# Context-block transposes for batches 1 to 3 moved from TensorE and ScalarE to DMA transposes on the SP queue

A Trainium2 kernel in raw Bass, reviewed for correctness before it was run.

## The reference

~~~python
import numpy as np
import jax
import jax.numpy as jnp
def _softmax(x, axis=-1):
    return jax.nn.softmax(x, axis=axis)
def _gelu(x):
    return jax.nn.gelu(x, approximate=True)
def _silu(x):
    return jax.nn.silu(x)
def _sigmoid(x):
    return jax.nn.sigmoid(x)
def _layernorm(x, axis=-1, eps=1e-05):
    m = jnp.mean(x, axis=axis, keepdims=True)
    v = jnp.var(x, axis=axis, keepdims=True)
    return (x - m) / jnp.sqrt(v + eps)
def _scatter_add(tgt, idx, src, axis=0):
    return tgt.at[idx].add(src)
def _segment_sum(src, seg, n):
    return jax.ops.segment_sum(src, seg, n)
kernel_name = 'mk_xattn_ffn_d1_seqx_r4_e16d03'
def setup_inputs(seed: int=0):
    np.random.seed(seed)
    _w = jnp.asarray
    def _rec_inputs():
        import jax
        import jax.numpy as jnp
        _rk = jax.random.key(seed)
        x = -7.109e-05 + 0.9999 * jax.random.normal(jax.random.fold_in(_rk, 1), (4, 512, 512), jnp.float32)
        _lenS = 512 - jax.random.randint(jax.random.fold_in(_rk, 7), (4,), 0, max(1, 512 // 4) + 1, jnp.int32)
        _lenS2 = 512 - jax.random.randint(jax.random.fold_in(_rk, 8), (4,), 0, max(1, 512 // 4) + 1, jnp.int32)
        _ctx_2048P = jax.random.normal(jax.random.fold_in(_rk, 11), (4, 16, 512), jnp.float32)
        _ctx_2048c = jax.random.dirichlet(jax.random.fold_in(_rk, 511), 0.3 * jnp.ones((16,), jnp.float32), (4, 512))
        _ctx_2048t = jnp.einsum('bsk,bkd->bsd', _ctx_2048c, _ctx_2048P)
        _ctx_2048t = _ctx_2048t * jax.lax.rsqrt(jnp.mean(jnp.square(_ctx_2048t)) + 1e-12) * 0.953939
        ctx_2048 = -3.05549e-07 + 0.0199987 * (_ctx_2048t + 0.3 * jax.random.normal(jax.random.fold_in(_rk, 611), (4, 512, 512), jnp.float32))
        return (x, ctx_2048)
    x, ctx_2048 = _rec_inputs()
    def _L0_xattn_setup():
        import jax, jax.numpy as jnp
        import numpy as np
        FP8_MAX = 448.0
        ACT_EPS = 0.0001
        W_EPS = 1e-06
        BLK = 128
        def quant_dequant_act_1x128(x):
            E, M, K = x.shape
            xb = x.reshape(E, M, K // BLK, BLK)
            amax = jnp.max(jnp.abs(xb), axis=-1, keepdims=True)
            safe = jnp.maximum(amax, ACT_EPS)
            q = (xb * (FP8_MAX / safe)).astype(jnp.float8_e4m3fn)
            return (q.astype(jnp.float32) * (safe / FP8_MAX)).reshape(E, M, K)
        def quant_dequant_weight_128x128(w):
            E, N, K = w.shape
            wb = w.reshape(E, N // BLK, BLK, K // BLK, BLK)
            amax = jnp.max(jnp.abs(wb), axis=(2, 4), keepdims=True)
            safe = jnp.maximum(amax, W_EPS)
            q = (wb * (FP8_MAX / safe)).astype(jnp.float8_e4m3fn)
            return (q.astype(jnp.float32) * (safe / FP8_MAX)).reshape(E, N, K)
        key = jax.random.key(seed)
        kx, kw = jax.random.split(key)
        E, M, K, N = (8, 1024, 512, 512)
        x = jax.random.normal(kx, (E, M, K), dtype=jnp.float32)
        weight = jax.random.normal(kw, (E, N, K), dtype=jnp.float32) * 0.02
        return {'x': x, 'weight': weight}
    _L0_xattn_all = _L0_xattn_setup()
    _L0_xattn_in = {k: v for k, v in _L0_xattn_all.items() if k in ()}
    del _L0_xattn_all
    def _L0_ffn_setup():
        import jax, jax.numpy as jnp
        import numpy as np
        H = 512
        I = 256
        K = 8
        E = 128
        TOPK = 4
        EPS = 1e-08
        key = jax.random.key(seed)
        ks = jax.random.split(key, 10)
        s = 0.02
        return {'x': jax.random.normal(ks[0], (4, 512, H), jnp.float32), 'w_router': jax.random.normal(ks[1], (H, E), jnp.float32) * s, 'w_gate': jax.random.normal(ks[2], (H, K * I), jnp.float32) * s, 'w_up': jax.random.normal(ks[3], (H, K * I), jnp.float32) * s, 'w_down': jax.random.normal(ks[4], (I, H), jnp.float32) * s, 'amplitudes': jax.random.normal(ks[5], (E, K, 2), jnp.float32) * 0.1, 'expert_scale': jnp.ones((E,), jnp.float32), 'shared_w_gate': jax.random.normal(ks[6], (H, 2 * I), jnp.float32) * s, 'shared_w_up': jax.random.normal(ks[7], (H, 2 * I), jnp.float32) * s, 'shared_w_down': jax.random.normal(ks[8], (2 * I, H), jnp.float32) * s}
    _L0_ffn_all = _L0_ffn_setup()
    _L0_ffn_in = {k: v for k, v in _L0_ffn_all.items() if k in ('w_router', 'w_gate', 'w_up', 'w_down', 'amplitudes', 'expert_scale', 'shared_w_gate', 'shared_w_up', 'shared_w_down')}
    del _L0_ffn_all
    return {'x': x, 'ctx_2048': ctx_2048, 'L0_ffn_w_router': _L0_ffn_in['w_router'], 'L0_ffn_w_gate': _L0_ffn_in['w_gate'], 'L0_ffn_w_up': _L0_ffn_in['w_up'], 'L0_ffn_w_down': _L0_ffn_in['w_down'], 'L0_ffn_amplitudes': _L0_ffn_in['amplitudes'], 'L0_ffn_expert_scale': _L0_ffn_in['expert_scale'], 'L0_ffn_shared_w_gate': _L0_ffn_in['shared_w_gate'], 'L0_ffn_shared_w_up': _L0_ffn_in['shared_w_up'], 'L0_ffn_shared_w_down': _L0_ffn_in['shared_w_down']}
def reference(x, ctx_2048, L0_ffn_w_router, L0_ffn_w_gate, L0_ffn_w_up, L0_ffn_w_down, L0_ffn_amplitudes, L0_ffn_expert_scale, L0_ffn_shared_w_gate, L0_ffn_shared_w_up, L0_ffn_shared_w_down):
    import jax
    import jax.numpy as jnp
    def _L0_xattn_ref(x, weight):
        import jax, jax.numpy as jnp
        import numpy as np
        FP8_MAX = 448.0
        ACT_EPS = 0.0001
        W_EPS = 1e-06
        BLK = 128
        def quant_dequant_act_1x128(x):
            E, M, K = x.shape
            xb = x.reshape(E, M, K // BLK, BLK)
            amax = jnp.max(jnp.abs(xb), axis=-1, keepdims=True)
            safe = jnp.maximum(amax, ACT_EPS)
            q = (xb * (FP8_MAX / safe)).astype(jnp.float8_e4m3fn)
            return (q.astype(jnp.float32) * (safe / FP8_MAX)).reshape(E, M, K)
        def quant_dequant_weight_128x128(w):
            E, N, K = w.shape
            wb = w.reshape(E, N // BLK, BLK, K // BLK, BLK)
            amax = jnp.max(jnp.abs(wb), axis=(2, 4), keepdims=True)
            safe = jnp.maximum(amax, W_EPS)
            q = (wb * (FP8_MAX / safe)).astype(jnp.float8_e4m3fn)
            return (q.astype(jnp.float32) * (safe / FP8_MAX)).reshape(E, N, K)
        xq = quant_dequant_act_1x128(x)
        wq = quant_dequant_weight_128x128(weight)
        return jnp.einsum('emk,enk->emn', xq, wq)
    def _L0_ffn_ref(x, w_router, w_gate, w_up, w_down, amplitudes, expert_scale, shared_w_gate, shared_w_up, shared_w_down):
        import jax, jax.numpy as jnp
        import numpy as np
        H = 512
        I = 256
        K = 8
        E = 128
        TOPK = 4
        EPS = 1e-08
        B, S, _ = x.shape
        T = B * S
        xt = x.reshape(T, H)
        probs = jax.nn.softmax(xt @ w_router, axis=-1)
        topk_p, topk_idx = jax.lax.top_k(probs, TOPK)
        topk_w = topk_p / (jnp.sum(topk_p, axis=-1, keepdims=True) + EPS)
        gate = (xt @ w_gate).reshape(T, K, I)
        up = (xt @ w_up).reshape(T, K, I)
        basis = jax.nn.silu(gate) * up
        p = amplitudes[..., 0] ** 2 + amplitudes[..., 1] ** 2
        mix = p / (jnp.sum(p, axis=-1, keepdims=True) + EPS)
        mix_sel = mix[topk_idx]
        mixed = jnp.einsum('tek,tki->tei', mix_sel, basis)
        down = jnp.einsum('tei,ih->teh', mixed, w_down)
        coeff = topk_w * expert_scale[topk_idx]
        out = jnp.einsum('teh,te->th', down, coeff)
        shared = jax.nn.silu(xt @ shared_w_gate) * (xt @ shared_w_up) @ shared_w_down
        out = out + shared
        return out.reshape(B, S, H)
    x = x + _L0_xattn_ref(_layernorm(x, axis=-1), ctx_2048)
    x = x + _L0_ffn_ref(_layernorm(x, axis=-1), L0_ffn_w_router, L0_ffn_w_gate, L0_ffn_w_up, L0_ffn_w_down, L0_ffn_amplitudes, L0_ffn_expert_scale, L0_ffn_shared_w_gate, L0_ffn_shared_w_up, L0_ffn_shared_w_down)
    return x
_drawn_inputs = setup_inputs
def setup_inputs(seed=0):
    import zlib
    import numpy as np
    out = dict(_drawn_inputs(seed))
    spreads = {'L0_ffn_expert_scale': (1.0, 0.6)}
    factors = {'L0_ffn_w_router': 8.0,
     'L0_ffn_w_gate': 4.639,
     'L0_ffn_w_up': 4.542,
     'L0_ffn_w_down': 4.53,
     'L0_ffn_amplitudes': 8.0,
     'L0_ffn_shared_w_gate': 2.759,
     'L0_ffn_shared_w_up': 2.702,
     'L0_ffn_shared_w_down': 2.705}
    for name, (base, spread) in spreads.items():
        noise = np.random.default_rng([zlib.crc32(name.encode()), seed]).standard_normal(out[name].shape)
        drawn = base * np.exp(spread * noise) if base else spread * noise
        out[name] = jnp.asarray(drawn.astype(out[name].dtype))
    for name, factor in factors.items():
        out[name] = (out[name] * factor).astype(out[name].dtype)
    return out
~~~

## The kernel before

This version passed the check below.

Parts that the change does not touch are left out, as marked.

~~~python
from contextlib import ExitStack
import concourse.bass as bass
from concourse import mybir
ALU = mybir.AluOpType
ACT = mybir.ActivationFunctionType
AX = mybir.AxisListType
F32 = mybir.dt.float32
F16 = mybir.dt.float16
BF16 = mybir.dt.bfloat16
U32 = mybir.dt.uint32
I32 = mybir.dt.int32
ABSMAX = bass.bass_isa.ReduceOp.absmax
P = 128
EXPONENT = 0x7F800000
FP8_MAX = 448.0
FP8_TINY = 2.0 ** -6
ROUND = 1.5 * 2.0 ** 20
ACT_EPS = 1e-4
W_EPS = 1e-6
LN_EPS = 1e-5
TOP_EPS = 1e-8
LN_GAIN = 2.0 ** 10
TO_2_14 = 2.0 ** -14
SMALLEST = 1e-30
# ... lines 25 to 39 left out
def build(nc, x, ctx, w_router, w_gate, w_up, w_down, amplitudes, expert_scale,
          s_gate, s_up, s_down, out):
    B, S, D = x.shape
    E = w_router.shape[1]
    I = w_down.shape[0]
    K = w_gate.shape[1] // I
    TOPK = 4
    KC = D // P
    NB = S // P
    TILES = B * NB
    CW = 512
    KPC = CW // I
    PAIRS = K // KPC
    IS = s_gate.shape[1]
    HW = I + IS
    HC = HW // P
    CHUNKS = 2 + 2 * (PAIRS + 1)
    DOWN = CHUNKS - 1
    GROUPS = [(0, 3)] + [(n, min(n + 2, CHUNKS)) for n in range(3, CHUNKS, 2)]
    assert IS == CW and D == CW and E == P and NB == 4 and KPC == 2 and KC == 4
    SLOT = {1: 0, 2: 1, 3: 2, 4: 3, 5: 5, 6: 6, 7: 4, 8: 0, 9: 1, 10: 2, DOWN: 3}
    ORDER = list(range(DOWN)) + [DOWN]
    LENT = {9: 5, 10: 6}
# ... lines 63 to 69 left out
    with ExitStack() as stack:
        def sb(name, shape, dt=F32):
            return stack.enter_context(nc.sbuf_tensor(name, shape, dt))
        def sem(name):
            return stack.enter_context(nc.semaphore(name))
# ... lines 75 to 166 left out
        def bank(name):
            return stack.enter_context(nc.psum_tensor(name, [P, 512], F32))
# ... lines 169 to 173 left out
        SIDE = HW // 2
# ... lines 175 to 180 left out
        consts = sem("consts")
        passed_dve = sem("passed_dve")
        mix_step = sem("mix_step")
        lane_flipped, lane_spread = sem("lane_flipped"), sem("lane_spread")
        w_summed, w_lane, w_hi_done, w_ready = sem("w_summed"), sem("w_lane"), sem("w_hi_done"), sem("w_ready")
        up_back_done = sem("up_back_done")
        ctx_maxed, ctx_lane = sem("ctx_maxed"), sem("ctx_lane")
        ctx_scaled_dve, ctx_scaled_act, ctx_scaled_pool = sem("ctx_scaled_dve"), sem("ctx_scaled_act"), sem("ctx_scaled_pool")
        ctx_mask, ctx_round_dve, ctx_round_pool = sem("ctx_mask"), sem("ctx_round_dve"), sem("ctx_round_pool")
        turned0, kept0, turned1, kept1 = sem("turned0"), sem("kept0"), sem("turned1"), sem("kept1")
        hT_in = [sem("hT_hi_in"), sem("hT_lo_in")]
        xT_in = sem("xT_in")
        zT_in = [sem("zT_hi_in"), sem("zT_lo_in")]
        y_done, y2_done = sem("y_done"), sem("y2_done")
        shared_abs = sem("shared_abs")
        stat_step, rstd_done = sem("stat_step"), sem("rstd_done")
        xq_step, x_round = sem("xq_step"), sem("x_round")
        att_full, att_step = sem("att_full"), sem("att_step")
        ln_step, rstd2_done = sem("ln_step"), sem("rstd2_done")
        z_hi_done, z_lo_done = sem("z_hi_done"), sem("z_lo_done")
        logit_full, top_step, exp_done = sem("logit_full"), sem("top_step"), sem("exp_done")
        weight_turned, weightT_kept = sem("weight_turned"), sem("weightT_kept")
        coef_full, coef_done = sem("coef_full"), sem("coef_done")
        gate_full, up_full, silu_done = sem("gate_full"), sem("up_full"), sem("silu_done")
        up_read, mix_acc = sem("up_read"), sem("mix_acc")
# ... lines 206 to 209 left out
        CTX_LANE, CTX_MASKS, CTX_ROUNDS = 4, 2, 2
        STAT_STEPS, RSTD_STEPS, XQ_STEPS, X_ROUNDS, ATT_STEPS, LN_STEPS = 4, 2, 7, 2, 16, 4
        TOP_STEPS, HID_STEPS, W_LANE, MIX_STEPS, MIX_ACC = 10, 6, 6, 6, 2 * PAIRS - 1
        HI, LO = 0, 1
        def lanes():
            out = [("ctx", 0)] + [("w", g) for g in range(len(GROUPS))]
            return out + [("ctx", b) for b in range(1, B)]
        LANES = lanes()
        def ctx_turns(t):
            j, b = t % NB, t // NB
            c = (b + 1) * NB
            if b + 1 >= B:
                return [], []
            if j == 1 and b > 0:
                return [], [c, c + 1]
            if j == 2:
                return ([], [c + 2, c + 3]) if b > 0 else ([c, c + 1], [c + 2, c + 3])
            return [], []
        def ctx_lanes_in(t):
            return t % NB == 0 and t > 0 and t // NB + 1 < B
        def uses0():
            out = [("ctx", c) for c in range(NB)] + [("z", 0), ("weight", 0), ("coef", 0), ("z", 1), ("weight", 1)]
            for t in range(1, TILES):
                front = t + 1 < TILES
                early, late = ctx_turns(t)
                if t % NB == 2 and t > 2:
                    early, late = late[:1], late[1:]
                out += [("coef", t)] + [("ctx", c) for c in early]
                out += [("ctx", c) for c in late] + [("weight", t + 1)] * front
            return out
        def uses1():
            def lane(what, i):
                return [("flip_" + what, i), ("spread_" + what, i)]
            out = lane("ctx", 0) + lane("w", 0) + [("x", 0)] + lane("w", 1) + [("x", 1)]
            out += lane("w", 2) + lane("w", 3) + [("z", 1)] + lane("w", 4) + lane("w", 5)
            for t in range(1, TILES):
                front, first = t + 1 < TILES, lane("ctx", 1) if t == 1 else []
                out += [("x", 2)] * (t == 1) + first
                if ctx_lanes_in(t):
                    out += lane("ctx", t // NB + 1)
            return out
        USES = [uses0(), uses1()]
        TURNS = [[use for use in uses if use[0] in ("ctx", "x", "z")] for uses in USES]
        def turn_of(bank, kind, i):
            return TURNS[bank].index((kind, i))
        def use(t, p):
# ... lines 256 to 258 left out
        def w_part(h, n):
            if n == 0:
                return wr[h][:].rearrange("p c w -> p (c w)")
            if n == DOWN:
                return wd[h][:].rearrange("p c w -> p (c w)")
            return wgu[:, n - 1, h].rearrange("p c w -> p (c w)")
        def w_staged(n):
            width = KC * E if n == 0 else HC * D if n == DOWN else KC * CW
            return y_out[:, 1, :] if n == 0 else stage[SLOT[n]][:, 0:width]
        def wait_scale(eng, n):
            group = [first <= n < end for first, end in GROUPS].index(True)
# ... lines 270 to 272 left out
        def wait_staged(eng, n):
            if n == 0:
                eng.wait_ge(router_in, 16)
            else:
                eng.wait_ge(stage_in[SLOT[n]], 16 * slot_uses(n) + (16 if n == DOWN else 0))
        def wait_first_tile(eng, n):
            p = (n - 1) // 2 - 1
            eng.wait_ge((gate_full, up_full)[(n - 1) % 2], use(0, p) + 1)
        def wait_ctx_rounded(eng, c):
            if c in (2, 3):
                eng.wait_ge(ctx_round_dve, CTX_ROUNDS * (c - 1))
            else:
                eng.wait_ge(ctx_round_pool, CTX_ROUNDS * (c + 1 if c < 2 else c - 1))
        def wait_z_turned(eng, t, h):
            if t >= 2:
                eng.wait_ge(zT_in[h], 16 * (t - 1))
            else:
                eng.wait_ge((turned0, turned1)[h], turn_of(h, "z", t) + 1)
        block = stack.enter_context(nc.Block())
        @block.sync
        def _(sp):
# ... lines 294 to 302 left out
            def load_chunk(n):
# ... lines 304 to 307 left out
                if slot_before(n):
                    wait_ready(sp, slot_before(n))
                    wait_first_tile(sp, slot_before(n))
                elif SLOT[n] == 4:
                    for c in (1, 3):
                        wait_ctx_rounded(sp, c)
                slot = stage[SLOT[n]]
                def put(dst0, src):
                    kc = src.shape[0] // P
                    w = src.shape[1]
                    sp.dma_start(slot[:, dst0:dst0 + kc * w].rearrange("p (c w) -> p c w", c=kc),
                                 src.rearrange("(c p) w -> p c w", p=P)).then_inc(stage_in[SLOT[n]], 16)
                if n == DOWN:
                    put(0, w_down)
                    put(I // P * D, s_down)
                else:
                    src = (s_gate, s_up) if n <= 2 else (w_gate, w_up)
                    col = 0 if n <= 2 else (n - 3) // 2 * CW
                    put(0, src[(n - 1) % 2][:, col:col + CW])
            def turn_h(s):
                wait_at(sp, down_full, s)
                sp.wait_ge(h_hi_done, s + 1)
                sp.dma_start_transpose(hT[HI][:], hs[HI][:]).then_inc(hT_in[HI], 16)
                sp.wait_ge(hid_step, HID_STEPS * (s + 1))
                sp.dma_start_transpose(hT[LO][:], hs[LO][:]).then_inc(hT_in[LO], 16)
            def turn_z(t):
                sp.wait_ge(up_full, use(t - 2, PAIRS - 1) + 1)
                sp.wait_ge(z_hi_done, t)
                sp.dma_start_transpose(zT[HI][:, t % 2], z[HI][:]).then_inc(zT_in[HI], 16)
                sp.wait_ge(z_lo_done, t)
                sp.dma_start_transpose(zT[LO][:, t % 2], z[LO][:]).then_inc(zT_in[LO], 16)
            def turn_x(t):
                sp.wait_ge(att_full, KC * t)
                sp.wait_ge(x_round, X_ROUNDS * (t + 1))
                sp.dma_start_transpose(x_qT[:], x_q[:]).then_inc(xT_in, 16)
            def store(s):
                sp.wait_ge(down_read, s + 1)
                sp.dma_start(out_t[s * P:(s + 1) * P, :], y_out[:, s % 2, :]).then_inc(stored[s % 2], 16)
            load_ctx(0, 0)
            load_x(0)
            for k in range(1, NB):
                load_ctx(0, k)
            load_chunk(0)
            load_chunk(1)
            sp.dma_start(amp[:], amplitudes).then_inc(small_in, 16)
            sp.dma_start(escale[:], expert_scale.rearrange("(e o) -> e o", o=1)).then_inc(small_in, 16)
            load_chunk(2)
            load_x(1)
            for n in (3, 4, 5, 6):
                load_chunk(n)
            load_x(2)
            for n in (7, 8, 9, 10, DOWN):
                load_chunk(n)
            wait_ready(sp, 7)
            wait_first_tile(sp, 7)
            for t in range(TILES):
                j, b = t % NB, t // NB
                if j == 0 and b + 1 < B:
                    for k in range(NB):
                        load_ctx(b + 1, k)
                if 3 <= t + 2 < TILES:
                    load_x(t + 2)
                if t >= 1:
                    turn_h(t - 1)
                if t == 2:
                    store(0)
                if t >= 2:
                    store(t - 1)
                if 2 <= t + 1 < TILES:
                    turn_z(t + 1)
                if 3 <= t + 2 < TILES:
                    turn_x(t + 2)
            turn_h(TILES - 1)
            store(TILES - 1)
            sp.wait_ge(stored[0], 16 * (TILES // 2))
            sp.wait_ge(stored[1], 16 * (TILES // 2))
        @block.gpsimd
        def _(pool):
            nc.gpsimd.memset(minus_half[:], -0.5).then_inc(made, 1)
            nc.gpsimd.iota(iota_i[:], [[1, P]], base=0, channel_multiplier=0).then_inc(made, 1)
            nc.gpsimd.memset(ones[:], 1.0).then_inc(made, 1)
            nc.gpsimd.memset(ident32[:], 0.0).then_inc(made, 1)
            pool.wait_ge(made, 4)
            nc.gpsimd.affine_select(out=ident32[:], in_=ident32[:], compare_op=ALU.not_equal, fill=1.0,
                                    base=0, pattern=[[-1, P]], channel_multiplier=1).then_inc(made, 1)
            nc.gpsimd.tensor_tensor(rstd[:], ones[:, 0:1], minus_half[:], ALU.pow).then_inc(made, 1)
            def scale_ctx(c):
                pool.wait_ge(ctx_lane, CTX_LANE * (c // NB + 1))
                k = c % NB
                c4 = lambda a: a.rearrange("p (c n) -> p c n", c=KC)
                nc.gpsimd.tensor_tensor(c4(ctx_in[:, k]), c4(ctx_in[:, k]),
                                        ctx_mul[:, k].unsqueeze(2).to_broadcast([P, KC, P]), ALU.mult
                                        ).then_inc(ctx_scaled_pool, 1)
            def round_ctx(c):
                k = c % NB
                ch = Chain(pool, ctx_round_pool, CTX_ROUNDS, c if c < 2 else c - 2)
                pool.wait_ge(ctx_mask, CTX_MASKS * (c + 1))
                ch.did(nc.gpsimd.tensor_tensor(ctx_in[:, k], ctx_in[:, k], ctx_m[:, k % 2], ALU.add))
                ch.sync()
                if c >= 2:
                    pool.wait_ge(turned0, turn_of(HI, "ctx", c - 2) + 1)
                ch.did(nc.gpsimd.tensor_tensor(ctx_q[:, k % 2], ctx_in[:, k], ctx_m[:, k % 2], ALU.subtract))
                ch.end()
            def rstd_of(t):
                pool.wait_ge(stat_step, STAT_STEPS * (t + 1))
                nc.gpsimd.tensor_tensor(rstd[:], var[:], minus_half[:], ALU.pow).then_inc(rstd_done, 1)
            def round_x(t):
                ch = Chain(pool, x_round, X_ROUNDS, t)
                pool.wait_ge(xq_step, XQ_STEPS * (t + 1))
                ch.did(nc.gpsimd.tensor_tensor(x_v[:], x_v[:], x_m[:], ALU.add))
                ch.sync()
                if t >= 1:
                    if t >= 4:
                        pool.wait_ge(xT_in, 16 * (t - 3))
                    else:
                        pool.wait_ge(turned1, turn_of(LO, "x", t - 1) + 1)
                ch.did(nc.gpsimd.tensor_tensor(x_q[:], x_v[:], x_m[:], ALU.subtract))
                ch.end()
            def rstd2_of(t):
                ch = Chain(pool, rstd2_done, RSTD_STEPS, t)
                pool.wait_ge(ln_step, LN_STEPS * t + 4)
                ch.did(nc.gpsimd.tensor_tensor(gain2[:], var2[:], minus_half[:], ALU.pow))
                ch.sync()
                ch.did(nc.gpsimd.tensor_tensor(shift2[:], neg_mean2[:], gain2[:], ALU.mult))
                ch.end()
            def mix_parts(t, p):
                pool.wait_ge(up_read, use(t, p) + 1)
                mixed = hid[:, t % 2, 0:I]
                one, two = part[:, p % 2, 0:I], part[:, p % 2, I:CW]
                done = MIX_ACC * t + max(2 * p - 1, 0)
                if p == 0:
                    wait_at(pool, hid_step, HID_STEPS * (t - 1))
                    nc.gpsimd.tensor_tensor(mixed, one, two, ALU.add).then_inc(mix_acc, 1)
                    return
                pool.wait_ge(mix_acc, done)
                nc.gpsimd.tensor_tensor(mixed, mixed, one, ALU.add).then_inc(mix_acc, 1)
                pool.wait_ge(mix_acc, done + 1)
                nc.gpsimd.tensor_tensor(mixed, mixed, two, ALU.add).then_inc(mix_acc, 1)
            pool.wait_ge(made, 6)
            rstd_of(0)
            round_ctx(0)
# ... lines 449 to 459 left out
            for t in range(1, TILES):
# ... lines 461 to 477 left out
                for c in late[:1]:
                    if t % NB == 1 or b == 0:
                        round_ctx(c)
                for c in late[1:]:
                    round_ctx(c)
                mix_parts(t, 1)
# ... lines 484 to 488 left out
        def _(act):
            def sum_w(n):
                wait_staged(act, n)
                if n in LENT:
                    wait_ready(act, LENT[n])
                    wait_first_tile(act, LENT[n])
                nc.scalar.activation(w_part(0, n).bitcast(BF16), w_staged(n), ACT.Abs,
                                     accum_out=w_max[:, n:n + 1]).then_inc(w_summed, 1)
            def scale_ctx(c):
                k = c % NB
                act.wait_ge(ctx_lane, CTX_LANE * (c // NB + 1))
                for kc in range(KC):
                    part_k = ctx_in[:, k, kc * P:(kc + 1) * P]
                    ins = nc.scalar.activation(part_k, part_k, ACT.Copy, scale=ctx_mul[:, k, kc:kc + 1])
                ins.then_inc(ctx_scaled_act, 1)
            def split_w(n):
                wait_scale(act, n)
                nc.scalar.activation(w_part(0, n), w_staged(n), ACT.Copy, scale=w_scale[:, n:n + 1]
                                     ).then_inc(w_hi_done, 1)
            def keep_ctx(c):
                b, k = c // NB, c % NB
                act.wait_ge(turned0, turn_of(HI, "ctx", c) + 1)
                if c == NB:
                    wait_ready(act, DOWN)
                nc.scalar.copy(ctx_qT[:, b, :, k * P:(k + 1) * P],
                               turned[0].bitcast(BF16)[:, 0:KC * P].rearrange("p (c n) -> p c n", c=KC)
                               ).then_inc(kept0, 1)
            def norm1(t):
                act.wait_ge(rstd_done, t + 1)
                wait_at(act, xq_step, XQ_STEPS * (t - 1) + 5)
                nc.scalar.activation(y[:], x_in[:, t % 2, :], ACT.Identity, bias=neg_mean[:]).then_inc(y_done, 1)
                act.wait_ge(y_done, 2 * t + 1)
                nc.scalar.activation(y[:], y[:], ACT.Copy, scale=rstd[:]).then_inc(y_done, 1)
            def keep_x(t):
                act.wait_ge(turned1, turn_of(LO, "x", t) + 1)
                wait_at(act, att_full, KC * t)
                nc.scalar.copy(x_qT[:].rearrange("p c n -> p (c n)"), turned[1].bitcast(BF16)[:, 0:KC * P]
                               ).then_inc(kept1, 1)
            def norm2(t):
                act.wait_ge(rstd2_done, RSTD_STEPS * (t + 1))
                if t == 1:
                    act.wait_ge(turned0, turn_of(HI, "z", 0) + 1)
                elif t > 1:
                    act.wait_ge(z_lo_done, t - 1)
                nc.scalar.activation(y2[:], x2[:, t % 3, :], ACT.Identity, bias=shift2[:], scale=gain2[:]
                                     ).then_inc(y2_done, 1)
                if t == 0:
                    return
                if t >= 2:
                    wait_z_turned(act, t - 1, HI)
                nc.scalar.activation(z[0][:], x2[:, t % 3, :], ACT.Identity, bias=shift2[:], scale=gain2[:]
                                     ).then_inc(z_hi_done, 1)
            def keep_z32():
                act.wait_ge(turned0, turn_of(HI, "z", 0) + 1)
                nc.scalar.copy(z32T.rearrange("p c n -> p (c n)"), turn_ps[0][:]).then_inc(kept0, 1)
            def keep_z(t):
                for h, full, kept in ((HI, turned0, kept0), (LO, turned1, kept1)):
                    act.wait_ge(full, turn_of(h, "z", t) + 1)
                    nc.scalar.copy(zT[h][:, t % 2].rearrange("p c n -> p (c n)"), turned[h][:, 0:KC * P]
                                   ).then_inc(kept, 1)
            def exps(t):
                nc.scalar.preload_act_table(ACT.Exp)
                act.wait_ge(top_step, TOP_STEPS * t + 4)
                nc.scalar.activation(prob[:], logit[:], ACT.Exp, bias=neg_max[:], accum_out=prob_sum[:]
                                     ).then_inc(exp_done, 1)
                nc.scalar.preload_act_table(ACT.Silu)
            def keep_weight(t):
                act.wait_ge(weight_turned, t + 1)
                wait_at(act, coef_full, t)
                nc.scalar.copy(weightT[:], turn_ps[0][:, side]).then_inc(weightT_kept, 1)
            def silus(t, p):
                k = use(t, p)
                act.wait_ge(gate_full, k + 1)
                wait_at(act, up_read, k - 1)
                n = chunk(p)
                nc.scalar.activation(silu[:, k % 2, :], gate_ps[k % 2][:], ACT.Silu,
                                     scale=w_back[:, n:n + 1] if t else 1.0 / LN_GAIN
                                     ).then_inc(silu_done, 1)
            def abs_shared(t):
                act.wait_ge(up_read, use(t, -1) + 1)
                nc.scalar.activation(hid_abs[:], hid[:, t % 2, I:HW], ACT.Abs,
                                     accum_out=shared_sum[:, t % 2:t % 2 + 1]).then_inc(shared_abs, 1)
            def h_hi(t):
                act.wait_ge(hid_step, HID_STEPS * t + 5)
                wait_at(act, hT_in[HI], 16 * t)
                nc.scalar.activation(hs[0][:], hid[:, t % 2, :], ACT.Copy, scale=hid_scale[:]
                                     ).then_inc(h_hi_done, 1)
# ... lines 576 to 610 left out
            split_w(7)
            keep_z(1)
            silus(0, 1)
            sum_w(9)
            silus(0, 2)
            sum_w(10)
            sum_w(DOWN)
            exps(1)
            split_w(8)
            silus(0, 3)
            for t in range(1, TILES):
                front, ahead = t + 1 < TILES, t + 2 < TILES
                early, late = ctx_turns(t)
                if t == 1:
                    keep_x(2)
                silus(t, -1)
                keep_weight(t)
                h_hi(t - 1)
                if t == 1:
                    split_w(9)
                silus(t, 0)
                if t == 1:
                    split_w(10)
                abs_shared(t)
                if front:
                    norm2(t + 1)
                if ahead:
                    norm1(t + 2)
                if t % NB == 2 and t > 2:
                    for c in late[:1]:
                        keep_ctx(c)
                silus(t, 1)
                if t == 1:
                    split_w(DOWN)
                for c in early[:1]:
                    keep_ctx(c)
                for c in late[:1]:
                    if t % NB == 1:
                        keep_ctx(c)
                for c in late[1:]:
                    if t % NB == 2 and t > 2:
                        keep_ctx(c)
                silus(t, 2)
                for c in early[1:]:
                    keep_ctx(c)
                for c in late[1:]:
                    if t % NB == 1:
                        keep_ctx(c)
                if front:
                    exps(t + 1)
                if t == 1:
                    scale_ctx(NB)
                    scale_ctx(NB + 1)
                if t == 2:
                    keep_ctx(late[0])
                silus(t, 3)
                if t == 2:
                    keep_ctx(late[1])
                if t == 1:
                    scale_ctx(NB + 2)
                    scale_ctx(NB + 3)
            h_hi(TILES - 1)
        @block.tensor
        def _(pe):
            HI_LO = ((0, 0), (0, 1), (1, 0))
            def bank_free(bank, kind, i):
                at = USES[bank].index((kind, i))
                if at == 0:
                    return
                was, n = USES[bank][at - 1]
                if was == "weight":
                    pe.wait_ge(weightT_kept, n + 1)
                elif was == "coef":
                    pe.wait_ge(coef_done, n + 1)
                elif was == "flip_ctx":
                    pe.wait_ge(ctx_lane, CTX_LANE * n + 1)
                elif was == "spread_ctx":
                    pe.wait_ge(ctx_lane, CTX_LANE * n + 3)
                elif was == "flip_w":
                    pe.wait_ge(w_lane, W_LANE * n + 1)
                elif was == "spread_w":
                    pe.wait_ge(w_lane, W_LANE * (n + 1))
                else:
                    pe.wait_ge((kept0, kept1)[bank], turn_of(bank, was, n) + 1)
            def flip_ctx(b):
                pe.wait_ge(ctx_maxed, NB * (b + 1))
# ... lines 697 to 710 left out
            def spread_w(g):
# ... lines 712 to 715 left out
                nc.tensor.matmul(turn_ps[1][:, SIDE:SIDE + n], ones[0:n, :], lane_diag[0:n, 0:n], start=True, stop=True
                                 ).then_inc(lane_spread, 1)
            def turn_ctx(c):
                wait_ctx_rounded(pe, c)
                bank_free(HI, "ctx", c)
                ps = turned[0].bitcast(BF16)
                for kc in range(KC):
                    cols = slice(kc * P, (kc + 1) * P)
                    mm = nc.tensor.transpose(ps[:, cols], ctx_q[:, c % 2, cols], identb[:])
                mm.then_inc(turned0, 1)
            def turn_x(t):
                pe.wait_ge(x_round, X_ROUNDS * (t + 1))
                bank_free(LO, "x", t)
                ps = turned[1].bitcast(BF16)
                for kc in range(KC):
                    mm = nc.tensor.transpose(ps[:, kc * P:(kc + 1) * P], x_q[:, kc * P:(kc + 1) * P], identb[:])
                mm.then_inc(turned1, 1)
            def attend(t, kc):
                if kc == 0:
                    if t >= 3:
                        pe.wait_ge(xT_in, 16 * (t - 2))
                    else:
                        pe.wait_ge(kept1, turn_of(LO, "x", t) + 1)
                    pe.wait_ge(kept0, turn_of(HI, "ctx", t // NB * NB + NB - 1) + 1)
                    wait_at(pe, down_read, t - 2)
                elif kc == 1:
                    wait_at(pe, top_step, TOP_STEPS * (t - 1) + 1 if t else 0)
                else:
                    pe.wait_ge(att_step, ATT_STEPS * t + (kc - 1) * NB)
                ps = (even_ps, odd_ps)[kc % 2]
                nc.tensor.matmul(ps[:], x_qT[:, kc, :], ctx_qT[:, t // NB, kc, :], start=True, stop=True
                                 ).then_inc(att_full, 1)
            def turn_z32():
                pe.wait_ge(y2_done, 1)
                bank_free(HI, "z", 0)
                for kc in range(KC):
                    mm = nc.tensor.transpose(turn_ps[0][:, kc * P:(kc + 1) * P], y2[:, kc * P:(kc + 1) * P], ident32[:])
                mm.then_inc(turned0, 1)
            def route32():
                pe.wait_ge(kept0, turn_of(HI, "z", 0) + 1)
                wait_staged(pe, 0)
                pe.wait_ge(att_step, ATT_STEPS)
# ... lines 758 to 761 left out
            def pair32(p, between={}):
                k, n = use(0, p), chunk(p)
                for i, (ps, full) in enumerate(((gate_ps[k % 2], gate_full), (up_ps[k % 2], up_full))):
                    for kc in range(KC):
                        if KC * i + kc in between:
                            between[KC * i + kc]()
                        if kc == 0:
                            pe.wait_ge(kept0, turn_of(HI, "z", 0) + 1)
                            wait_staged(pe, n + i)
                            wait_at(pe, (silu_done, up_read)[i], k - 1)
# ... lines 772 to 785 left out
            def route(t):
                if t >= 2:
                    pe.wait_ge(zT_in[HI], 16 * (t - 1))
                    pe.wait_ge(zT_in[LO], 16 * (t - 1))
                else:
                    pe.wait_ge(kept0, turn_of(HI, "z", t) + 1)
                    pe.wait_ge(kept1, turn_of(LO, "z", t) + 1)
                if t == 1:
                    wait_ready(pe, 0)
# ... lines 795 to 801 left out
                mm.then_inc(logit_full, 1)
            def pair(t, p, between={}):
                k, n = use(t, p), chunk(p)
                for i, (ps, full) in enumerate(((gate_ps[k % 2], gate_full), (up_ps[k % 2], up_full))):
# ... lines 806 to 818 left out
            def turn_weight(t):
                pe.wait_ge(top_step, TOP_STEPS * (t + 1) - 2)
                bank_free(HI, "weight", t)
                nc.tensor.transpose(turn_ps[0][:, side], weight[:], ident32[:]).then_inc(weight_turned, 1)
            def coefs(t):
                pe.wait_ge(weightT_kept, t + 1)
# ... lines 825 to 829 left out
            def down(t):
                if t == 0:
                    wait_ready(pe, DOWN)
                if t + 2 < TILES:
                    pe.wait_ge(att_step, ATT_STEPS * (t + 2) + 3 * NB)
# ... lines 835 to 848 left out
            spread_ctx(0)
            turn_ctx(0)
            flip_w(0)
            spread_w(0)
            turn_ctx(1)
            turn_ctx(2)
            turn_x(0)
            turn_ctx(3)
            for kc in range(KC):
                attend(0, kc)
            turn_z32()
            route32()
            pair32(-1, {1: lambda: flip_w(1), 4: lambda: spread_w(1), 6: lambda: [turn_x(1), attend(1, 0)]})
            pair32(0, {2: lambda: [attend(1, 1), flip_w(2)], 4: lambda: spread_w(2), 5: lambda: attend(1, 2),
                       7: lambda: [turn_weight(0), attend(1, 3)]})
            pair32(1, {2: lambda: coefs(0), 5: lambda: flip_w(3), 7: lambda: spread_w(3)})
            pair32(2, {5: lambda: [turn_z(1, HI), turn_z(1, LO)]})
            pair32(3, {0: lambda: route(1), 1: lambda: flip_w(4), 4: lambda: spread_w(4), 5: lambda: flip_w(5)})
            spread_w(5)
            for t in range(1, TILES):
                s, u = t - 1, t + 1
                front, lanes_now = u < TILES, ctx_lanes_in(t)
                early, late = ctx_turns(t)
                shared = {4: lambda: turn_weight(t)}
                if t == 1:
                    shared[2] = lambda: turn_x(2)
                if front:
                    shared[6] = lambda: attend(u, 0)
                    shared[7] = lambda: attend(u, 1)
                pair(t, -1, shared)
                zero = {0: lambda: coefs(t)}
                if front:
                    zero[2] = lambda: attend(u, 2)
                    zero[6] = lambda: attend(u, 3)
                pair(t, 0, zero)
                if t > 1:
                    down(s)
                if early:
                    pair(t, 1, {5: lambda: turn_ctx(early[0])})
                elif late and t % NB == 2:
                    pair(t, 1, {7: lambda: turn_ctx(late[0])})
                else:
                    pair(t, 1)
                third = {}
                second = {6: lambda: route(u)} if front else {}
                if t == 1:
                    third[1] = lambda: flip_ctx(1)
                    third[5] = lambda: spread_ctx(1)
                if late and t % NB == 2 and t > 2:
                    second[4] = lambda: turn_ctx(late[1])
                elif early:
                    second[3] = lambda: turn_ctx(early[1])
                    third[1] = lambda: turn_ctx(late[0])
                    third[6] = lambda: turn_ctx(late[1])
                elif late:
                    second[4] = lambda: turn_ctx(late[0])
                    third[3] = lambda: turn_ctx(late[1])
                if lanes_now:
                    third[1] = lambda: flip_ctx(t // NB + 1)
                    third[5] = lambda: spread_ctx(t // NB + 1)
                pair(t, 2, second)
                pair(t, 3, third)
                if t == 1:
                    down(s)
            down(TILES - 1)
        @block.vector
        def _(dve):
            def max_ctx(c):
                k = c % NB
# ... lines 918 to 920 left out
            def lane_ctx(b):
                n = NB * KC
                ch = Chain(dve, ctx_lane, CTX_LANE, b)
                dve.wait_ge(lane_flipped, LANES.index(("ctx", b)) + 1)
                ch.did(nc.vector.tensor_reduce(lane_top[0:n], turn_ps[1][0:n, side], AX.X, ALU.max))
                ch.sync()
                ch.did(nc.vector.tensor_scalar(lane_diag[0:n, 0:n], ident32[0:n, 0:n], lane_top[0:n], None, ALU.mult))
                return ch
            def scales_ctx(ch, b):
                n = NB * KC
                rows = ctx_scale[:, b * NB:(b + 1) * NB, :].rearrange("p t c -> p (t c)")
                dve.wait_ge(lane_spread, LANES.index(("ctx", b)) + 1)
                ch.did(nc.vector.tensor_scalar(rows, turn_ps[1][:, SIDE:SIDE + n], W_EPS, 1.0 / FP8_MAX, ALU.max, ALU.mult))
                ch.sync()
# ... lines 935 to 961 left out
            def round_ctx(c):
# ... lines 963 to 966 left out
                ch.sync()
                dve.wait_ge(turned0, turn_of(HI, "ctx", c - 2) + 1)
                ch.did(nc.vector.tensor_tensor(ctx_q[:, k % 2], ctx_in[:, k], ctx_m[:, k % 2], ALU.subtract))
                ch.end()
# ... lines 971 to 1079 left out
            def combine(t, p):
# ... lines 1081 to 1087 left out
                dve.wait_ge(coef_done, t + 1)
                wait_at(dve, mix_acc, MIX_ACC * t + max(2 * (p - 2), 0) + 1 if p >= 2 else MIX_ACC * (t - 1) + (2 * (p + 2)))
                for i in range(KPC):
                    cols = slice(i * I, (i + 1) * I)
# ... lines 1092 to 1299 left out
_INS = ["x", "ctx_2048", "L0_ffn_w_router", "L0_ffn_w_gate", "L0_ffn_w_up", "L0_ffn_w_down",
        "L0_ffn_amplitudes", "L0_ffn_expert_scale", "L0_ffn_shared_w_gate", "L0_ffn_shared_w_up",
        "L0_ffn_shared_w_down"]
def kernel(**inputs):
# ... lines 1304 to 1309 left out
    for name in _INS:
        a = _np.ascontiguousarray(inputs[name])
        arrays[f"in_{name}"] = a
        args.append(nc.dram_tensor(f"in_{name}", a.shape, _mybir.dt.from_np(a.dtype), kind="ExternalInput").ap())
    x = inputs["x"]
    args.append(nc.dram_tensor("out_0", x.shape, _mybir.dt.float32, kind="ExternalOutput").ap())
# ... lines 1316 to 1319 left out
~~~

## The change

The quantised context blocks of batches 1, 2 and 3 (chunks 4 to 15) used to be transposed by TensorE into PSUM bank 0 and copied out by ScalarE. This version has the SP queue transpose each block straight from `ctx_q` into `ctx_qT` by DMA, with one completion semaphore per `ctx_q` half. Batch 0 keeps the TensorE path. TensorE and ScalarE lose that work, and bank 0 then only alternates between weight transposes and coefficients.

~~~diff
--- before.py
+++ after.py
@@ -189,8 +189,9 @@
         ctx_mask, ctx_round_dve, ctx_round_pool = sem("ctx_mask"), sem("ctx_round_dve"), sem("ctx_round_pool")
         turned0, kept0, turned1, kept1 = sem("turned0"), sem("kept0"), sem("turned1"), sem("kept1")
         hT_in = [sem("hT_hi_in"), sem("hT_lo_in")]
         xT_in = sem("xT_in")
+        ctxT_in = [sem(f"ctxT_in{i}") for i in range(2)]
         zT_in = [sem("zT_hi_in"), sem("zT_lo_in")]
         y_done, y2_done = sem("y_done"), sem("y2_done")
         shared_abs = sem("shared_abs")
         stat_step, rstd_done = sem("stat_step"), sem("rstd_done")
@@ -230,13 +231,9 @@
         def uses0():
             out = [("ctx", c) for c in range(NB)] + [("z", 0), ("weight", 0), ("coef", 0), ("z", 1), ("weight", 1)]
             for t in range(1, TILES):
                 front = t + 1 < TILES
-                early, late = ctx_turns(t)
-                if t % NB == 2 and t > 2:
-                    early, late = late[:1], late[1:]
-                out += [("coef", t)] + [("ctx", c) for c in early]
-                out += [("ctx", c) for c in late] + [("weight", t + 1)] * front
+                out += [("coef", t)] + [("weight", t + 1)] * front
             return out
         def uses1():
             def lane(what, i):
                 return [("flip_" + what, i), ("spread_" + what, i)]
@@ -339,8 +336,14 @@
             def turn_x(t):
                 sp.wait_ge(att_full, KC * t)
                 sp.wait_ge(x_round, X_ROUNDS * (t + 1))
                 sp.dma_start_transpose(x_qT[:], x_q[:]).then_inc(xT_in, 16)
+            def turn_ctx(c):
+                b, k = c // NB, c % NB
+                if c == NB:
+                    wait_ready(sp, DOWN)
+                sp.wait_ge(ctx_round_pool, CTX_ROUNDS * (c - 1))
+                sp.dma_start_transpose(ctx_qT[:, b, :, k * P:(k + 1) * P], ctx_q[:, c % 2, :]).then_inc(ctxT_in[c % 2], 16)
             def store(s):
                 sp.wait_ge(down_read, s + 1)
                 sp.dma_start(out_t[s * P:(s + 1) * P, :], y_out[:, s % 2, :]).then_inc(stored[s % 2], 16)
             load_ctx(0, 0)
@@ -372,10 +375,17 @@
                 if t == 2:
                     store(0)
                 if t >= 2:
                     store(t - 1)
+                early, late = ctx_turns(t)
+                if t % NB == 2 and t > 2:
+                    early, late = late[:1], late[1:]
+                for c in early:
+                    turn_ctx(c)
                 if 2 <= t + 1 < TILES:
                     turn_z(t + 1)
+                for c in late:
+                    turn_ctx(c)
                 if 3 <= t + 2 < TILES:
                     turn_x(t + 2)
             turn_h(TILES - 1)
             store(TILES - 1)
@@ -403,9 +413,11 @@
                 ch = Chain(pool, ctx_round_pool, CTX_ROUNDS, c if c < 2 else c - 2)
                 pool.wait_ge(ctx_mask, CTX_MASKS * (c + 1))
                 ch.did(nc.gpsimd.tensor_tensor(ctx_in[:, k], ctx_in[:, k], ctx_m[:, k % 2], ALU.add))
                 ch.sync()
-                if c >= 2:
+                if c >= NB + 2:
+                    pool.wait_ge(ctxT_in[c % 2], 16 * ((c - NB) // 2))
+                elif c >= NB:
                     pool.wait_ge(turned0, turn_of(HI, "ctx", c - 2) + 1)
                 ch.did(nc.gpsimd.tensor_tensor(ctx_q[:, k % 2], ctx_in[:, k], ctx_m[:, k % 2], ALU.subtract))
                 ch.end()
             def rstd_of(t):
@@ -507,10 +519,8 @@
                                      ).then_inc(w_hi_done, 1)
             def keep_ctx(c):
                 b, k = c // NB, c % NB
                 act.wait_ge(turned0, turn_of(HI, "ctx", c) + 1)
-                if c == NB:
-                    wait_ready(act, DOWN)
                 nc.scalar.copy(ctx_qT[:, b, :, k * P:(k + 1) * P],
                                turned[0].bitcast(BF16)[:, 0:KC * P].rearrange("p (c n) -> p c n", c=KC)
                                ).then_inc(kept0, 1)
             def norm1(t):
@@ -619,9 +629,8 @@
             split_w(8)
             silus(0, 3)
             for t in range(1, TILES):
                 front, ahead = t + 1 < TILES, t + 2 < TILES
-                early, late = ctx_turns(t)
                 if t == 1:
                     keep_x(2)
                 silus(t, -1)
                 keep_weight(t)
@@ -635,38 +644,18 @@
                 if front:
                     norm2(t + 1)
                 if ahead:
                     norm1(t + 2)
-                if t % NB == 2 and t > 2:
-                    for c in late[:1]:
-                        keep_ctx(c)
                 silus(t, 1)
                 if t == 1:
                     split_w(DOWN)
-                for c in early[:1]:
-                    keep_ctx(c)
-                for c in late[:1]:
-                    if t % NB == 1:
-                        keep_ctx(c)
-                for c in late[1:]:
-                    if t % NB == 2 and t > 2:
-                        keep_ctx(c)
                 silus(t, 2)
-                for c in early[1:]:
-                    keep_ctx(c)
-                for c in late[1:]:
-                    if t % NB == 1:
-                        keep_ctx(c)
                 if front:
                     exps(t + 1)
                 if t == 1:
                     scale_ctx(NB)
                     scale_ctx(NB + 1)
-                if t == 2:
-                    keep_ctx(late[0])
                 silus(t, 3)
-                if t == 2:
-                    keep_ctx(late[1])
                 if t == 1:
                     scale_ctx(NB + 2)
                     scale_ctx(NB + 3)
             h_hi(TILES - 1)
@@ -735,9 +724,13 @@
                     if t >= 3:
                         pe.wait_ge(xT_in, 16 * (t - 2))
                     else:
                         pe.wait_ge(kept1, turn_of(LO, "x", t) + 1)
-                    pe.wait_ge(kept0, turn_of(HI, "ctx", t // NB * NB + NB - 1) + 1)
+                    if t >= NB:
+                        for i in range(2):
+                            pe.wait_ge(ctxT_in[i], 8 * NB * (t // NB))
+                    else:
+                        pe.wait_ge(kept0, turn_of(HI, "ctx", NB - 1) + 1)
                     wait_at(pe, down_read, t - 2)
                 elif kc == 1:
                     wait_at(pe, top_step, TOP_STEPS * (t - 1) + 1 if t else 0)
                 else:
@@ -867,9 +860,8 @@
             spread_w(5)
             for t in range(1, TILES):
                 s, u = t - 1, t + 1
                 front, lanes_now = u < TILES, ctx_lanes_in(t)
-                early, late = ctx_turns(t)
                 shared = {4: lambda: turn_weight(t)}
                 if t == 1:
                     shared[2] = lambda: turn_x(2)
                 if front:
@@ -882,28 +874,14 @@
                     zero[6] = lambda: attend(u, 3)
                 pair(t, 0, zero)
                 if t > 1:
                     down(s)
-                if early:
-                    pair(t, 1, {5: lambda: turn_ctx(early[0])})
-                elif late and t % NB == 2:
-                    pair(t, 1, {7: lambda: turn_ctx(late[0])})
-                else:
-                    pair(t, 1)
+                pair(t, 1)
                 third = {}
                 second = {6: lambda: route(u)} if front else {}
                 if t == 1:
                     third[1] = lambda: flip_ctx(1)
                     third[5] = lambda: spread_ctx(1)
-                if late and t % NB == 2 and t > 2:
-                    second[4] = lambda: turn_ctx(late[1])
-                elif early:
-                    second[3] = lambda: turn_ctx(early[1])
-                    third[1] = lambda: turn_ctx(late[0])
-                    third[6] = lambda: turn_ctx(late[1])
-                elif late:
-                    second[4] = lambda: turn_ctx(late[0])
-                    third[3] = lambda: turn_ctx(late[1])
                 if lanes_now:
                     third[1] = lambda: flip_ctx(t // NB + 1)
                     third[5] = lambda: spread_ctx(t // NB + 1)
                 pair(t, 2, second)
~~~

## The check

The check is the build for the chip, then a run in the instruction-level simulator with its race detector on. The run must end, and the outputs must be finite and agree with the reference within bounds. The ways it can end:

A. it passes
B. a data race: two accesses to the same memory (SBUF, PSUM or DRAM) that nothing orders, a PSUM bank conflict among them
C. a semaphore race: a wait that different increments can meet, or an increment or clear that is not ordered with a wait and can change what the wait sees
D. deadlock or hang: instructions wait on each other for ever, whether the build finds the cycle, the simulator stops, or the run times out
E. NaN or inf turns up in an output or on the way
F. wrong values: finite, but they differ from the reference by more than the check allows
G. a read of memory that was never written or still holds another tile's data, or an access out of bounds
H. the build refuses the kernel: no space, an operand or instruction that the hardware rules do not allow, or a check of the builder such as low-precision accumulation
I. the chip stops the program with an error

## The review, before the run

**`ctx_q` reuse (two halves).** Pool writes `ctx_q[:, k % 2]`. SP reads it after `sp.wait_ge(ctx_round_pool, CTX_ROUNDS * (c - 1))`. Pool's chain index is `c - 2`, so chunk 4 ends at 6 and chunk 5 at 8, which equals 2·(c−1).
- Chunks 4 and 5 wait on `turned0` for TensorE's turns of chunks 2 and 3, which remain in `uses0`.
- Chunks 6, 8, 10 wait for `ctxT_in[0]` at 16, 32, 48, which is exactly the completion of chunks 4, 6, 8. The odd half is the same.

**`ctxT_in` counts.** Chunk c+2's DMA needs its rounding, and that rounding waited for chunk c's full count. One DMA per semaphore is therefore in flight, which avoids the shared-semaphore hazard in the Trainium skill, "DMA: Bandwidth & Descriptors". `attend` waits for `8 * NB * (t // NB)`, giving 32, 64, 96 on each half. That is two, four and six DMAs, hence all four blocks of each batch.

**`ctx_qT` storage.** ScalarE's `wait_ready(act, DOWN)` guarded the first write of batch 1, evidently because the region is lent before that. The same wait now stands in SP, and later turns follow it in SP order. `down(0)` already needs the same condition, so it blocks nothing. Batches occupy separate slices, so writes for b+1 do not touch what `attend` reads for b.

**Bank 0 and `kept0`.** `uses0` becomes ctx 0–3, z0, weight0, coef0, z1, weight1, coef1, weight2, and so on. The remaining turn indices keep their values (ctx 0–3, z0 = 4, z1 = 5). Weight t+1 now waits `coef_done` at t+1, and `coefs(t)` waits `weightT_kept`. No visible `turn_of` call names a ctx chunk above 3.

**Deadlock, the main suspicion.** SP runs in order. At t=2, after load_x(4), it does turn_h(1), store(0), store(1), T4, T5, turn_z(3), T6, T7, turn_x(4), where Tc is the DMA turn of chunk c. Pool's `round_ctx(6)` now waits for T4, which waits for `down_read` = 2.
- `combine(2,2)` and `combine(2,3)` need TensorE past `route(3)`. That needs turn_z(3), and so store(1). VectorE's read of down(1) must therefore already precede both combines.
- After `round_ctx(7)` Pool goes directly to `mix_parts(t, 1)`. `norm1(t+2)` and `norm2(t+1)` gate `silus(t, 1)`, so their rstd work had to come before that point in the passing version. Nothing needed for `down_read` = 2 sits behind the blocked rounding.
- T4 and T5 ahead of turn_z(3) need only roundings 4 and 5. The old TensorE order also had both turns before `route(3)`.
- At t=5, T8 and T9 stand ahead of turn_x(7), which is first needed in tile 6. At t=6, T10 needs T8 and T11 needs T9, both issued a tile earlier. Tiles 9 and 10 repeat this.

No cycle is found.

**Transpose operand, the place that deserves least trust.** The destination `ctx_qT[:, b, :, k * P:(k + 1) * P]` is [128, 4, 128] with a 512-element middle step. The visible DMA transposes use destinations written as whole tiles or whole slots. The type is 2-byte (the TensorE path bitcasts to BF16), each inner run is 256 bytes, the 128-column start offset is a multiple of 32 bytes, and there are 128 partitions. This meets the constraints in the Trainium skill, "DMA: Bandwidth & Descriptors". A builder that insists on a contiguous destination would refuse it. A race detector that compares bounding ranges would see T4 and T5 overlap, though their bytes are disjoint.

**Transposing streams.** Every DMA transpose visible in the code is issued by SP, so there is one stream.

**Layout and numerics.** The required result is out[p, kc, n] = in[n, kc·128+p], the form already used for `x_qT`. The move is exact, so values do not change.

**Leftover names.** `early` and `late` are gone from the ScalarE and TensorE loops, and their visible uses went with them. SP computes its own.

Chances: A 80, B 5, C 1, D 5, E 0.5, F 2, G 0.5, H 5.5, I 0.5.
Forecast: A

## The result

The version passed the check. It also gave the right result on a Trainium2 chip.

## An earlier try

An earlier version of this change failed with a semaphore race:

~~~text
SemaphoreRace: Pool (I-500) waits for semaphore $141 ctxT_in >= 16, which can be met by SP (I-122) (incremented it to 16) and also by SP (I-124) (incremented it to 32): on hardware the wait may pass after either.
~~~

From that version to this one:

~~~diff
--- before.py
+++ after.py
@@ -184,19 +184,19 @@
         lane_flipped, lane_spread = sem("lane_flipped"), sem("lane_spread")
         w_summed, w_lane, w_hi_done, w_ready = sem("w_summed"), sem("w_lane"), sem("w_hi_done"), sem("w_ready")
         up_back_done = sem("up_back_done")
         ctx_maxed, ctx_lane = sem("ctx_maxed"), sem("ctx_lane")
         ctx_scaled_dve, ctx_scaled_act, ctx_scaled_pool = sem("ctx_scaled_dve"), sem("ctx_scaled_act"), sem("ctx_scaled_pool")
         ctx_mask, ctx_round_dve, ctx_round_pool = sem("ctx_mask"), sem("ctx_round_dve"), sem("ctx_round_pool")
         turned0, kept0, turned1, kept1 = sem("turned0"), sem("kept0"), sem("turned1"), sem("kept1")
         hT_in = [sem("hT_hi_in"), sem("hT_lo_in")]
         xT_in = sem("xT_in")
-        ctxT_in = sem("ctxT_in")
+        ctxT_in = [sem(f"ctxT_in{i}") for i in range(2)]
         zT_in = [sem("zT_hi_in"), sem("zT_lo_in")]
         y_done, y2_done = sem("y_done"), sem("y2_done")
         shared_abs = sem("shared_abs")
         stat_step, rstd_done = sem("stat_step"), sem("rstd_done")
         xq_step, x_round = sem("xq_step"), sem("x_round")
         att_full, att_step = sem("att_full"), sem("att_step")
         ln_step, rstd2_done = sem("ln_step"), sem("rstd2_done")
         z_hi_done, z_lo_done = sem("z_hi_done"), sem("z_lo_done")
         logit_full, top_step, exp_done = sem("logit_full"), sem("top_step"), sem("exp_done")
@@ -336,19 +336,19 @@
             def turn_x(t):
                 sp.wait_ge(att_full, KC * t)
                 sp.wait_ge(x_round, X_ROUNDS * (t + 1))
                 sp.dma_start_transpose(x_qT[:], x_q[:]).then_inc(xT_in, 16)
             def turn_ctx(c):
                 b, k = c // NB, c % NB
                 if c == NB:
                     wait_ready(sp, DOWN)
                 sp.wait_ge(ctx_round_pool, CTX_ROUNDS * (c - 1))
-                sp.dma_start_transpose(ctx_qT[:, b, :, k * P:(k + 1) * P], ctx_q[:, c % 2, :]).then_inc(ctxT_in, 16)
+                sp.dma_start_transpose(ctx_qT[:, b, :, k * P:(k + 1) * P], ctx_q[:, c % 2, :]).then_inc(ctxT_in[c % 2], 16)
             def store(s):
                 sp.wait_ge(down_read, s + 1)
                 sp.dma_start(out_t[s * P:(s + 1) * P, :], y_out[:, s % 2, :]).then_inc(stored[s % 2], 16)
             load_ctx(0, 0)
             load_x(0)
             for k in range(1, NB):
                 load_ctx(0, k)
             load_chunk(0)
             load_chunk(1)
@@ -409,19 +409,19 @@
                                         ctx_mul[:, k].unsqueeze(2).to_broadcast([P, KC, P]), ALU.mult
                                         ).then_inc(ctx_scaled_pool, 1)
             def round_ctx(c):
                 k = c % NB
                 ch = Chain(pool, ctx_round_pool, CTX_ROUNDS, c if c < 2 else c - 2)
                 pool.wait_ge(ctx_mask, CTX_MASKS * (c + 1))
                 ch.did(nc.gpsimd.tensor_tensor(ctx_in[:, k], ctx_in[:, k], ctx_m[:, k % 2], ALU.add))
                 ch.sync()
                 if c >= NB + 2:
-                    pool.wait_ge(ctxT_in, 16 * (c - NB - 1))
+                    pool.wait_ge(ctxT_in[c % 2], 16 * ((c - NB) // 2))
                 elif c >= NB:
                     pool.wait_ge(turned0, turn_of(HI, "ctx", c - 2) + 1)
                 ch.did(nc.gpsimd.tensor_tensor(ctx_q[:, k % 2], ctx_in[:, k], ctx_m[:, k % 2], ALU.subtract))
                 ch.end()
             def rstd_of(t):
                 pool.wait_ge(stat_step, STAT_STEPS * (t + 1))
                 nc.gpsimd.tensor_tensor(rstd[:], var[:], minus_half[:], ALU.pow).then_inc(rstd_done, 1)
             def round_x(t):
                 ch = Chain(pool, x_round, X_ROUNDS, t)
@@ -720,19 +720,20 @@
                     mm = nc.tensor.transpose(ps[:, kc * P:(kc + 1) * P], x_q[:, kc * P:(kc + 1) * P], identb[:])
                 mm.then_inc(turned1, 1)
             def attend(t, kc):
                 if kc == 0:
                     if t >= 3:
                         pe.wait_ge(xT_in, 16 * (t - 2))
                     else:
                         pe.wait_ge(kept1, turn_of(LO, "x", t) + 1)
                     if t >= NB:
-                        pe.wait_ge(ctxT_in, 16 * NB * (t // NB))
+                        for i in range(2):
+                            pe.wait_ge(ctxT_in[i], 8 * NB * (t // NB))
                     else:
                         pe.wait_ge(kept0, turn_of(HI, "ctx", NB - 1) + 1)
                     wait_at(pe, down_read, t - 2)
                 elif kc == 1:
                     wait_at(pe, top_step, TOP_STEPS * (t - 1) + 1 if t else 0)
                 else:
                     pe.wait_ge(att_step, ATT_STEPS * t + (kc - 1) * NB)
                 ps = (even_ps, odd_ps)[kc % 2]
                 nc.tensor.matmul(ps[:], x_qT[:, kc, :], ctx_qT[:, t // NB, kc, :], start=True, stop=True
~~~

## Which parts matter

Each of these was run through the same check:

- the change without its part at lines 343 to 378 (from `def store(s):`) of the kernel before: deadlocked ("DeadlockException: Deadlock detected! / simulate(): machine quiescent with 14 timeline(s) still parked — deadlock: /   core 0 I-1147: parked on SemWait { wait: SyncWait { sync_type: semaphore, id: 170, ant_name: Some("hid_step"), wait_mode: sem_ge_imm, wait_value: Some(17), wait_reg: None }, receive_overhead_ns: 4 }")
- the change without its part at lines 407 to 623 (from `if c >= 2:`) of the kernel before: was refused by the build ("ValueError: ('ctx', 4) is not in list /   line 394, in build: @block.gpsimd /   line 490, in _: round_ctx(c)")

## Why

**One semaphore per `ctx_q` half.** This is what the earlier try decides. There, all blocks raised a single `ctxT_in`. Pool waited `16 * (c - NB - 1)`, which is 16 only for block 6. The tool reported that this wait "can be met by SP (I-122) (incremented it to 16) and also by SP (I-124) (incremented it to 32)". By the counts, these are the transposes of blocks 4 and 5. Block 4 reads half 0 and block 5 half 1, and nothing makes the second wait for the first. Increments from both could fill the count while block 4 was still reading the half that Pool was about to overwrite.

The version that passes uses `ctxT_in[c % 2]` and waits `16 * ((c - NB) // 2)`.
- On half 0 the transposes are those of blocks 4, 6, 8 and so on.
- Block 6's transpose waits for `ctx_round_pool` at `CTX_ROUNDS * (c - 1)`, which is 10. That is the end of rounding 6.
- The last step of rounding 6 comes after the wait for 16 on half 0.

So no two transposes that raise one of these semaphores are in flight together, and each multiple of 16 has one source. `attend` then waits for 32, 64 and 96 on both halves. Those are two, four and six transposes per half, which is every block of each batch.

**The SP transposes and Pool's waits belong together.** Without the SP part the run deadlocked. Only one of 14 parked timelines is printed, a wait for `hid_step` at 17. Among the printed waits, only ScalarE's `h_hi(2)` has that value: 6·2 + 5.

A path consistent with it runs as follows. In trip t=2 of Pool, `round_ctx(6)` stands before `mix_parts(t, 1)` and waits for `ctxT_in[0]`, which nobody raises. `combine(2, 3)` on VectorE waits for `mix_acc` at 17, the last increment of `mix_parts(2, 1)`. The hidden activations of tile 2 then never finish. Pool's own parked wait is not shown.

**Turn numbers of bank 0.** `uses0` no longer lists context blocks above 3, so a count on `turned0` for them would be meaningless. `turn_of` looks the block up in the list, and a stale use stops the build. With Pool's old wait kept, the build refused it with "('ctx', 4) is not in list", raised from `round_ctx`. That is block 6 asking for block 4. `bank_free` follows the same list, so, from t=1 on, weight t+1 now waits for `coef_done` of tile t.

**SP order.** SP now holds context transposes ahead of later work.
- At t=2, blocks 4 and 5 precede `turn_z(3)`. The old TensorE code also turned both before `route(3)`.
- At t=6, block 10 precedes `turn_z(7)`. The old code also turned it, in `pair(6, 1)`, before `route(7)`.

The full run ended, so no cycle exists.

**Destination.** The build accepted the slice of `ctx_qT` with its 512-element middle step. The detector raised nothing between blocks, and the values agree.

**Not settled.** `wait_ready(sp, DOWN)` before block 4 replaces ScalarE's guard on the first write of batch 1. A version that lacks only this wait was not run, nor was one with a shifted half count.

## On a chip

The Trainium skill, "DMA: Bandwidth & Descriptors", says that transposes in flight from two descriptor streams can silently corrupt each other. Every DMA transpose visible in the code is issued by SP, which makes one stream, and this version also gave the right result on a Trainium2 chip.

## The review in hindsight

The forecast was right. The deciding step was the count on `ctxT_in`: "One DMA per semaphore is therefore in flight, which avoids the shared-semaphore hazard". The earlier try failed on exactly that hazard, with one semaphore for both halves.

The check that "No visible `turn_of` call names a ctx chunk above 3" also held. The run with Pool's old wait shows that the build refuses such a call.

The place named as least trusted, the stepped transpose destination, caused no trouble in the build, the simulator or on the chip.

The deadlock argument for t=2 was sound. It took the order of VectorE's work from the version that passed, since any other order would have hung there already. One small gap: at t=6 the review checked what blocks 10 and 11 need, but not that block 10 now stands ahead of `turn_z(7)`. The removed `pair(t, 1, {7: lambda: turn_ctx(late[0])})` closes it, because the old code turned block 10 before `route(7)` as well.

## What to carry to other kernels

When work moves from an engine to DMA, count how many transfers that raise one semaphore can be in flight when a wait is pending. Two free-running transfers on one semaphore make a wait for less than their total ambiguous; here one semaphore per buffer half, with each refill gated on the full count of that half's last transfer and each transfer gated on its refill, gave every multiple of 16 a single source. Move all waits that counted the old work in the same change: here a forgotten wait stopped the build, and new waits without the transfers that raise them deadlocked.
